# Projection stage re-pipelined: transposes one group ahead, a second ScalarE copy in place of the XT store DMA, and reordered loads and stores on the sync queue

A Trainium2 kernel in raw Bass, reviewed for correctness before it was run.

## The reference

~~~python
import numpy as np
import jax
import jax.numpy as jnp
def _softmax(x, axis=-1):
    return jax.nn.softmax(x, axis=axis)
def _gelu(x):
    return jax.nn.gelu(x, approximate=True)
def _silu(x):
    return jax.nn.silu(x)
def _sigmoid(x):
    return jax.nn.sigmoid(x)
def _layernorm(x, axis=-1, eps=1e-05):
    m = jnp.mean(x, axis=axis, keepdims=True)
    v = jnp.var(x, axis=axis, keepdims=True)
    return (x - m) / jnp.sqrt(v + eps)
def _scatter_add(tgt, idx, src, axis=0):
    return tgt.at[idx].add(src)
def _segment_sum(src, seg, n):
    return jax.ops.segment_sum(src, seg, n)
kernel_name = 'mk_prb_d1_jaxref_r4_d58d8e'
def setup_inputs(seed: int=0):
    np.random.seed(seed)
    _w = jnp.asarray
    def _L0_attn_setup():
        import jax, jax.numpy as jnp
        import numpy as np
        D_MODEL = 256
        N_HEADS = 16
        D_HEAD = D_MODEL // N_HEADS
        SEQ = 1024
        BATCH = 1
        key = jax.random.key(seed)
        kx, kq, kk, kv, ko = jax.random.split(key, 5)
        scale = (1.0 / D_MODEL) ** 0.5
        return {'x': jax.random.normal(kx, (BATCH, SEQ, D_MODEL), dtype=jnp.float32), 'W_Q': jax.random.normal(kq, (D_MODEL, D_MODEL), dtype=jnp.float32) * scale, 'W_K': jax.random.normal(kk, (D_MODEL, D_MODEL), dtype=jnp.float32) * scale, 'W_V': jax.random.normal(kv, (D_MODEL, D_MODEL), dtype=jnp.float32) * scale, 'W_o': jax.random.normal(ko, (D_MODEL, D_MODEL), dtype=jnp.float32) * scale}
    _L0_attn_in = _L0_attn_setup()
    def _L0_ffn_setup():
        import jax, jax.numpy as jnp
        import numpy as np
        E = 16
        F_C = 2.0
        D = 256
        I = 4 * D
        IS = 2 * D
        B, S = (4, 256)
        key = jax.random.key(seed)
        ks = jax.random.split(key, 8)
        w = 0.02
        return {'hidden_states': jax.random.normal(ks[0], (B, S, D), dtype=jnp.float32), 'gate_w': jax.random.normal(ks[1], (E, D), dtype=jnp.float32) * w, 'Wg': jax.random.normal(ks[2], (E, I, D), dtype=jnp.float32) * w, 'Wu': jax.random.normal(ks[3], (E, I, D), dtype=jnp.float32) * w, 'Wd': jax.random.normal(ks[4], (E, D, I), dtype=jnp.float32) * w, 'Sg': jax.random.normal(ks[5], (IS, D), dtype=jnp.float32) * w, 'Su': jax.random.normal(ks[6], (IS, D), dtype=jnp.float32) * w, 'Sd': jax.random.normal(ks[7], (D, IS), dtype=jnp.float32) * w}
    _L0_ffn_in = _L0_ffn_setup()
    _d = {'L0_attn_x': _L0_attn_in['x'], 'L0_attn_W_Q': _L0_attn_in['W_Q'], 'L0_attn_W_K': _L0_attn_in['W_K'], 'L0_attn_W_V': _L0_attn_in['W_V'], 'L0_attn_W_o': _L0_attn_in['W_o'], 'L0_ffn_gate_w': _L0_ffn_in['gate_w'], 'L0_ffn_Wg': _L0_ffn_in['Wg'], 'L0_ffn_Wu': _L0_ffn_in['Wu'], 'L0_ffn_Wd': _L0_ffn_in['Wd'], 'L0_ffn_Sg': _L0_ffn_in['Sg'], 'L0_ffn_Su': _L0_ffn_in['Su'], 'L0_ffn_Sd': _L0_ffn_in['Sd']}
    _x0 = _d['L0_attn_x']
    _d['L0_attn_x'] = jax.random.normal(jax.random.fold_in(jax.random.key(seed), 1), (1, 4096, 256), dtype=_x0.dtype)
    del _x0
    return _d
def reference(L0_attn_x, L0_attn_W_Q, L0_attn_W_K, L0_attn_W_V, L0_attn_W_o, L0_ffn_gate_w, L0_ffn_Wg, L0_ffn_Wu, L0_ffn_Wd, L0_ffn_Sg, L0_ffn_Su, L0_ffn_Sd):
    def _L0_attn_ref(x, W_Q, W_K, W_V, W_o):
        import jax, jax.numpy as jnp
        import numpy as np
        D_MODEL = 256
        N_HEADS = 16
        D_HEAD = D_MODEL // N_HEADS
        SEQ = 1024
        BATCH = 1
        B, S, _ = x.shape
        def heads(w):
            return (x @ w).reshape(B, S, N_HEADS, D_HEAD).transpose(0, 2, 1, 3)
        Q, K, V = (heads(W_Q), heads(W_K), heads(W_V))
        scores = jnp.einsum('bhqd,bhkd->bhqk', Q, K) / D_HEAD ** 0.5
        causal = jnp.triu(jnp.full((S, S), -jnp.inf, dtype=scores.dtype), k=1)
        scores = scores + causal
        probs = jax.nn.softmax(scores, axis=-1)
        out = jnp.einsum('bhqk,bhkd->bhqd', probs, V)
        out = out.transpose(0, 2, 1, 3).reshape(B, S, D_MODEL)
        return out @ W_o
    def _L0_ffn_ref(hidden_states, gate_w, Wg, Wu, Wd, Sg, Su, Sd):
        import jax, jax.numpy as jnp
        import numpy as np
        E = 16
        F_C = 2.0
        D = 256
        I = 4 * D
        IS = 2 * D
        B, S = (4, 256)
        b, s, d = hidden_states.shape
        T = b * s
        C = int(T * F_C / E)
        flat_x = hidden_states.reshape(T, d)
        logits = flat_x @ gate_w.T
        scores = jax.nn.softmax(logits, axis=-1).T
        topk_weight, topk_idx = jax.lax.top_k(scores, C)
        xg = flat_x[topk_idx]
        g = jnp.einsum('ecd,eid->eci', xg, Wg)
        u = jnp.einsum('ecd,eid->eci', xg, Wu)
        h = jax.nn.gelu(g, approximate=False) * u
        eo = jnp.einsum('eci,edi->ecd', h, Wd)
        eo = eo * topk_weight[..., None]
        flat_out = jnp.zeros_like(flat_x).at[topk_idx.reshape(-1)].add(eo.reshape(-1, d))
        out = flat_out.reshape(b, s, d)
        sg = hidden_states @ Sg.T
        su = hidden_states @ Su.T
        shared = jax.nn.gelu(sg, approximate=False) * su @ Sd.T
        return out + shared
    x = L0_attn_x
    xn = _layernorm(x, axis=-1)
    x = x + _L0_attn_ref(xn, L0_attn_W_Q, L0_attn_W_K, L0_attn_W_V, L0_attn_W_o) + _L0_ffn_ref(xn, L0_ffn_gate_w, L0_ffn_Wg, L0_ffn_Wu, L0_ffn_Wd, L0_ffn_Sg, L0_ffn_Su, L0_ffn_Sd)
    return x
_drawn_inputs = setup_inputs
def setup_inputs(seed=0):
    import zlib
    import numpy as np
    out = dict(_drawn_inputs(seed))
    spreads = {}
    factors = {'L0_ffn_gate_w': 8.0,
     'L0_ffn_Wg': 8.0,
     'L0_ffn_Wu': 8.0,
     'L0_ffn_Wd': 8.0,
     'L0_attn_W_Q': 8.0,
     'L0_attn_W_K': 8.0,
     'L0_attn_W_V': 8.0,
     'L0_attn_W_o': 8.0,
     'L0_ffn_Sg': 8.0,
     'L0_ffn_Su': 8.0,
     'L0_ffn_Sd': 8.0}
    for name, (base, spread) in spreads.items():
        noise = np.random.default_rng([zlib.crc32(name.encode()), seed]).standard_normal(out[name].shape)
        drawn = base * np.exp(spread * noise) if base else spread * noise
        out[name] = jnp.asarray(drawn.astype(out[name].dtype))
    for name, factor in factors.items():
        out[name] = (out[name] * factor).astype(out[name].dtype)
    return out
~~~

## The kernel before

This version passed the check below.

Parts that the change does not touch are left out, as marked.

~~~python
import concourse.bass as bass
from concourse import mybir
from contextlib import ExitStack
F32 = mybir.dt.float32
F32R = mybir.dt.float32r
BF16 = mybir.dt.bfloat16
I32 = mybir.dt.int32
U32 = mybir.dt.uint32
ACT = mybir.ActivationFunctionType
ALU = mybir.AluOpType
AX = mybir.AxisListType
P = 128
T = 4096
D = 256
DC = D // P
H = 16
DH = D // H
E = 16
CAP = 2 * T // E
IE = 4 * D
IS = 2 * D
NT = T // P
GT = 512
NG = T // GT
TG = GT // P
VW = 32
HG = 4
NHG = H // HG
TERMS = [(0, 0), (0, 1), (1, 0), (1, 1), (0, 2), (2, 0)]
KR = len(TERMS) * DH
KM = KR + 3
TW = D + E
NEG = -1e30
EPS = 1e-5
class Core:
    def __init__(self, nc, ctx):
        self.nc, self.ctx = nc, ctx
    def sb(self, name, shape, dt=F32):
        return self.ctx.enter_context(self.nc.sbuf_tensor(name, shape, dt))
    def bank(self, name, dt=F32, n=1):
        return self.ctx.enter_context(self.nc.psum_tensor(name, [P, 512 * n], dt))
    def sem(self, name):
        return self.ctx.enter_context(self.nc.semaphore(name))
# ... lines 44 to 53 left out
def wait_alone(k, eng, sem, value):
    eng.wait_ge(sem, value)
    eng.sem_inc(k.s_alone[eng.engine], 1)
def constants(nc, k):
    k.identf = k.sb("identf", [P, P])
    k.identb = k.sb("identb", [P, P], BF16)
    k.before = k.sb("before", [P, P], BF16)
# ... lines 61 to 64 left out
    s = k.sem("s_const")
    with nc.Block() as block:
        @block.gpsimd
        def _(eng):
            fills = [(k.identf, 0.0), (k.identb, 0.0), (k.onesf, 1.0), (k.onesb, 1.0), (k.before, 1.0),
                     (k.maskqk, 0.0), (k.maskkq, 0.0)]
            for buf, v in fills:
                eng.memset(buf[:, :], v).then_inc(s, 1)
            eng.wait_ge(s, len(fills))
            for buf, op, base, ch, st, fill in [
                (k.identf, ALU.not_equal, 0, 1, -1, 1.0),
                (k.identb, ALU.not_equal, 0, 1, -1, 1.0),
                (k.before, ALU.is_gt, 0, -1, 1, 0.0),
# ... lines 78 to 82 left out
def project(nc, k, x, wq, wk, wv, gate):
    ctx = ExitStack()
    c = Core(nc, ctx)
    with ctx:
        X = [c.sb(f"p_x{s}", [P, TG, D]) for s in range(2)]
        XN = [c.sb(f"p_xn{s}", [P, TG, D]) for s in range(2)]
        XS = [c.sb(f"p_xs{s}", [P, DC, GT]) for s in range(2)]
        WQK = c.sb("p_wqk", [P, 2, DC, D])
        WVG = c.sb("p_wvg", [P, DC, D + E])
        VP = [c.sb(f"p_v{s}", [P, TG, H, VW]) for s in range(2)]
        PTS = [c.sb(f"p_parts{s}", [P, 4, 3, GT], BF16) for s in range(2)]
        R = c.sb("p_rest", [P, 4, GT])
        ST = c.sb("p_st", [P, TG, 6])
        MV = c.sb("p_mv", [P, TG, 2])
        VE = c.sb("p_ve", [P, TG])
        SD = c.sb("p_sd", [P, TG])
        Y0 = c.sb("p_y0", [P, TG])
        Y1 = c.sb("p_y1", [P, TG])
        RS = c.sb("p_rs", [P, TG])
        pT = [c.bank(f"p_pt{n}") for n in range(2)]
        pV = [c.bank(f"p_pv{n}") for n in range(2)]
        pQ = [c.bank(f"p_pq{n}") for n in range(4)]
        s_w = c.sem("p_w")
        s_x = [c.sem(f"p_sx{s}") for s in range(2)]
        s_ve, s_sd, s_xn, s_dve = (c.sem(f"p_{n}") for n in ("ve", "sd", "xn_", "dve"))
        s_tab = c.sem("p_tab")
        s_tr, s_xs, s_qk, s_v, s_vev = (c.sem(f"p_{n}") for n in ("tr", "xs", "qk", "v", "vev"))
        s_hi, s_r, s_mid, s_lo = (c.sem(f"p_{n}") for n in ("hi", "r", "mid", "lo"))
        s_xt = [c.sem(f"p_xt{s}") for s in range(2)]
        s_vst = [c.sem(f"p_vst{s}") for s in range(2)]
        s_pst = [c.sem(f"p_pst{s}") for s in range(2)]
        s_vp = c.sem("p_vp")
        xg = x.rearrange("a (g k p) d -> (a g) p k d", k=TG, p=P)
        tabg = k.table.rearrange("(g k p) w -> g p k w", k=TG, p=P)
        vdg = k.vd.rearrange("(g k p) w -> g p k w", k=TG, p=P)
        with nc.Block() as block:
            @block.sync
            def _(eng):
                for s in range(2):
                    eng.dma_start(X[s][:, :, :], xg[s]).then_inc(s_x[s], 16)
                for n, w in enumerate((wq, wk)):
                    eng.dma_start(WQK[:, n, :, :], w.rearrange("(c p) n -> p c n", p=P)).then_inc(s_w, 16)
                eng.dma_start(WVG[:, :, 0:D], wv.rearrange("(c p) n -> p c n", p=P)).then_inc(s_w, 16)
                eng.dma_start(WVG[:, :, D:D + E], gate.rearrange("(c p) n -> p c n", p=P)).then_inc(s_w, 16)
                for s in range(2):
                    eng.sem_inc(s_xt[s], 16)
                def group(i, s, load):
                    g = 2 * i + s
                    if load:
                        wait_alone(k, eng, s_xn, g + 1)
                        eng.dma_start(X[s][:, :, :], xg[g + 2]).then_inc(s_x[s], 16)
                    wait_alone(k, eng, s_xn, g + 1)
                    eng.dma_start(tabg[g][:, :, 0:D], XN[s][:, :, :]).then_inc(s_tab, 16)
                    wait_alone(k, eng, s_xs, 2 * (g + 1) + 2)
                    eng.dma_start(k.XT[:, :, bass.ds(g * GT, GT)], XS[s][:, :, :]).then_inc(s_xt[s], 16)
                    wait_alone(k, eng, s_vev, 4 * (g + 1) + 2)
                    eng.dma_start(vdg[g], VP[s][:, :, :, :].rearrange("p k h w -> p k (h w)")).then_inc(s_vst[s], 16)
                    for m in range(4):
                        wait_alone(k, eng, s_lo, 4 * g + m + 1 + 4)
                        eng.dma_start(k.qkd[m // 2, :, (m % 2) * P:(m % 2 + 1) * P, bass.ds(g * GT, GT)]
                                      .rearrange("t r n -> r t n"), PTS[s][:, m, :, :]).then_inc(s_pst[s], 16)
                with eng.Fori(0, NG // 2 - 1) as i:
                    for s in range(2):
                        group(i, s, True)
                for s in range(2):
                    group(NG // 2 - 1, s, False)
                eng.wait_ge(s_tab, 16 * NG)
                for s in range(2):
                    eng.wait_ge(s_xt[s], 16 * (NG // 2) + 16)
                    eng.wait_ge(s_pst[s], 64 * (NG // 2) + 64)
                    eng.wait_ge(s_vst[s], 16 * (NG // 2) + 16)
            @block.vector
            def _(eng):
                ch = Chain(eng, s_dve)
                for s in range(2):
                    ch(eng.memset(VP[s][:, :, :, :], 0.0))
                for s in range(2):
                    ch(eng.memset(VP[s][:, :, :, DH:DH + 1], 1.0))
                base = ch.n
                NORM = TG + 1 + 5
                def norm(i, s):
                    g = 2 * i + s
                    eng.wait_ge(s_x[s], 16 * i + 16)
                    for t in range(TG):
                        last = eng.bn_stats(ST[:, t, :], X[s][:, t, :])
                        last.then_inc(s_dve, 1)
                    first = base + g * NORM
                    wait_alone(k, eng, s_dve, first + TG)
                    for t in range(TG):
                        last = eng.bn_aggr(MV[:, t, :], ST[:, t, :])
                    last.then_inc(s_dve, 1)
                    eng.wait_ge(s_dve, first + TG + 1)
                    eng.tensor_scalar(VE[:, :], MV[:, :, 1], EPS, None, ALU.add).then_inc(s_ve, 1)
                    eng.wait_ge(s_sd, g + 1)
                    n = [first + TG + 1]
                    def link(ins):
                        n[0] += 1
                        ins.then_inc(s_dve, 1)
                        eng.wait_ge(s_dve, n[0])
                    link(eng.reciprocal(Y0[:, :], SD[:, :]))
                    link(eng.tensor_tensor(Y1[:, :], Y0[:, :], Y0[:, :], ALU.mult))
                    link(eng.tensor_tensor(Y1[:, :], Y1[:, :], VE[:, :], ALU.mult))
                    link(eng.tensor_scalar(Y1[:, :], Y1[:, :], -0.5, 1.5, ALU.mult, ALU.add))
                    link(eng.tensor_tensor(RS[:, :], Y0[:, :], Y1[:, :], ALU.mult))
                    for t in range(TG):
                        last = eng.tensor_scalar(XN[s][:, t, :], X[s][:, t, :], MV[:, t, 0:1], RS[:, t:t + 1],
                                                 ALU.subtract, ALU.mult)
                        if t == TG - 1:
                            last.then_inc(s_xn, 1)
                def evacuate(i, s):
                    g = 2 * i + s
                    eng.wait_ge(s_vst[s], 16 * i + 16)
                    for t in range(TG):
                        eng.wait_ge(s_v, 4 * g + t + 1)
                        ps = pV[t % 2]
                        eng.tensor_copy(k.SC[:, :, bass.ds(4 * g + t, 1)].rearrange("p e o -> p (e o)"),
                                        ps[:, D:D + E])
                        eng.tensor_copy(VP[s][:, t, :, 0:DH],
                                        ps[:, 0:D].rearrange("p (h d) -> p h d", h=H)).then_inc(s_vev, 1)
                    for m in range(4):
                        eng.wait_ge(s_hi, 4 * g + m + 1)
                        eng.wait_ge(s_lo, 4 * g + m + 1)
                        eng.scalar_tensor_tensor(out=R[:, m, :], in0=pQ[m][:, :], scalar=0.25 if m < 2 else 1.0,
                                                 in1=PTS[s][:, m, 0, :], op0=ALU.mult,
                                                 op1=ALU.subtract).then_inc(s_r, 1)
                for s in range(2):
                    eng.sem_inc(s_vst[s], 16)
                norm(0, 0)
                norm(0, 1)
                with eng.Fori(0, NG // 2 - 1) as i:
                    for s in range(2):
                        g = 2 * i + s
                        eng.wait_ge(s_tr, g + 1)
                        eng.wait_ge(s_tab, 16 * g + 16)
                        norm(i + 1, s)
                        evacuate(i, s)
                for s in range(2):
                    evacuate(NG // 2 - 1, s)
            @block.scalar
            def _(eng):
                for s in range(2):
                    eng.sem_inc(s_pst[s], 64)
                def root(g):
                    eng.wait_ge(s_ve, g + 1)
                    eng.activation(SD[:, :], VE[:, :], ACT.Sqrt).then_inc(s_sd, 1)
                def group(i, s, ahead):
                    g = 2 * i + s
                    eng.wait_ge(s_tr, g + 1)
                    eng.wait_ge(s_xt[s], 16 * i + 16)
                    for d in range(DC):
                        eng.copy(XS[s][:, d, :], pT[d][:, :]).then_inc(s_xs, 1)
                    if ahead:
                        root(g + 2)
                    eng.wait_ge(s_pst[s], 64 * i + 64)
                    for m in range(4):
                        eng.wait_ge(s_qk, 4 * g + m + 1)
                        eng.mul(PTS[s][:, m, 0, :], pQ[m][:, :], 0.25 if m < 2 else 1.0).then_inc(s_hi, 1)
                    for m in range(4):
                        eng.wait_ge(s_r, 4 * g + m + 1 + 4)
                        eng.copy(PTS[s][:, m, 1, :], R[:, m, :]).then_inc(s_mid, 1)
                root(0)
                root(1)
                with eng.Fori(0, NG // 2 - 1) as i:
                    for s in range(2):
                        group(i, s, True)
                for s in range(2):
                    group(NG // 2 - 1, s, False)
            @block.gpsimd
            def _(eng):
                eng.sem_inc(s_lo, 4)
                def group(i, s):
                    g = 2 * i + s
                    for m in range(4):
                        eng.wait_ge(s_mid, 4 * g + m + 1)
                        eng.tensor_tensor(PTS[s][:, m, 2, :], R[:, m, :], PTS[s][:, m, 1, :],
                                          ALU.subtract).then_inc(s_lo, 1)
                with eng.Fori(0, NG // 2) as i:
                    for s in range(2):
                        group(i, s)
            @block.tensor
            def _(eng):
                eng.sem_inc(s_xs, 2)
                eng.sem_inc(s_vev, 2)
                eng.sem_inc(s_r, 4)
                eng.wait_ge(s_w, 64)
                with eng.Fori(0, NG // 2) as i:
                    for s in range(2):
                        g = 2 * i + s
                        eng.wait_ge(s_xn, g + 1)
                        eng.wait_ge(s_xs, 2 * g + 2)
                        for d in range(DC):
                            for t in range(TG):
                                last = eng.transpose(pT[d][:, t * P:(t + 1) * P], XN[s][:, t, d * P:(d + 1) * P],
                                                     k.identf[:, :])
                        last.then_inc(s_tr, 1)
                        eng.wait_ge(s_xs, 2 * (g + 1) + 2)
                        for t in range(TG):
                            eng.wait_ge(s_vev, 4 * g + t + 1)
                            for d in range(DC):
                                last = eng.matmul(pV[t % 2][:, 0:D + E], XS[s][:, d, t * P:(t + 1) * P],
                                                  WVG[:, d, :], start=d == 0, stop=d == DC - 1)
                            last.then_inc(s_v, 1)
                        for m in range(4):
                            eng.wait_ge(s_r, 4 * g + m + 1)
                            for d in range(DC):
                                last = eng.matmul(pQ[m][:, :], WQK[:, m // 2, d, (m % 2) * P:(m % 2 + 1) * P],
                                                  XS[s][:, d, :], start=d == 0, stop=d == DC - 1)
                            last.then_inc(s_qk, 1)
class Scores:
    def __init__(self, k):
        self.k = k
        k.TH = k.sb("r_th", [P, E], I32)
        k.BIT = k.sb("r_bit", [P, E], I32)
        k.CAND = k.sb("r_cand", [P, E], I32)
        k.GE = k.sb("r_ge", [P, E, NT], BF16)
        k.CN = k.sb("r_cn", [P, E])
        k.MK = k.sb("r_mk", [P, E], I32)
        k.RUN = k.sb("r_run", [P, E, NT])
        k.IOTA = k.sb("r_iota", [P, 32])
        k.PCOL = k.sb("r_pcol", [P, 1])
        k.TROW = k.sb("r_trow", [P, NT])
        k.ZB = k.sb("r_zb", [P, 512], BF16)
        k.s_cn = k.sem("r_scn")
        k.s_bis = k.sem("r_bis")
        self.MX = k.sb("r_mx", [P, NT])
        self.ST = k.sb("r_st", [P, NT, E])
        self.s_d, self.s_lg, self.s_exp, self.s_dq, self.s_st, self.s_io = (
            k.sem(f"r_{n}") for n in ("d", "lg", "exp", "dq", "sst", "io"))
    def gpsimd(self, eng):
        k = self.k
        eng.iota(k.IOTA[:, :], [[1, 32]], base=0, channel_multiplier=0, allow_small_or_imprecise_dtypes=True)
        eng.iota(k.PCOL[:, :], [[1, 1]], base=0, channel_multiplier=1, allow_small_or_imprecise_dtypes=True)
        eng.iota(k.TROW[:, :], [[P, NT]], base=0, channel_multiplier=0, allow_small_or_imprecise_dtypes=True)
        eng.memset(k.ZB[:, :], 0.0)
        eng.memset(k.RUN[:, :, :], 1.0).then_inc(self.s_io, 1)
# ... lines 318 to 322 left out
    def sync(self, eng):
        eng.wait_ge(self.s_st, 1)
        eng.dma_start(self.k.table.rearrange("(t p) w -> p t w", p=P)[:, :, D:TW],
                      self.ST[:, :, :]).then_inc(self.s_dq, 16)
    def vector(self, eng):
# ... lines 328 to 347 left out
class Lists:
# ... lines 349 to 369 left out
    def slots_dve(self, eng, banks):
# ... lines 371 to 390 left out
        ch(eng.tensor_copy(flat(self.LO), flat(self.LOI)))
        eng.sem_inc(self.s_slot, 1)
        eng.sem_inc(self.s_ohf, 2)
    def slots_pe(self, eng, banks, acc):
        k, flat = self.k, lambda b: b[:, :, :].rearrange("p e t -> p (e t)")
        for n, (ps, w, m) in enumerate(zip(banks, (k.onesb, k.before) * 2, (self.ABV,) * 2 + (self.EQU,) * 2)):
            eng.wait_ge(self.s_msk, n // 2 + 1)
            last = eng.matmul(ps[:, :], w[:, :], flat(m), start=True, stop=True)
        last.then_inc(self.s_pre, 1)
        eng.matmul(acc[:, :], k.ZB[:, 0:P], k.ZB[:, :], start=True, stop=False, skip_group_check=True)
        eng.wait_ge(self.s_slot, 1)
    def rows_dve(self, eng, t, s):
        k = self.k
        eng.wait_ge(self.s_ohf, t + 1)
        eng.tensor_tensor(self.ONE[s][:, :, :], k.IOTA[:, None, 0:16].to_broadcast([P, E, 16]),
                          self.HI[:, :, bass.ds(t, 1)].to_broadcast([P, E, 16]), ALU.is_equal).then_inc(self.s_one, 1)
        eng.tensor_tensor(self.OLO[s][:, :, :], k.IOTA[:, None, :].to_broadcast([P, E, 32]),
                          self.LO[:, :, bass.ds(t, 1)].to_broadcast([P, E, 32]), ALU.is_equal)
        eng.wait_ge(self.s_one, t + 1)
        eng.tensor_scalar(self.OHI[s][:, :, 0, :], self.ONE[s][:, :, :], k.PCOL[:, 0:1], None, ALU.mult)
        eng.tensor_scalar(self.OHI[s][:, :, 1, :], self.ONE[s][:, :, :], k.TROW[:, bass.ds(t, 1)], None,
                          ALU.mult).then_inc(self.s_oh, 1)
    def rows_pe(self, eng, t, s, acc):
        eng.wait_ge(self.s_oh, t + 1)
        for q in range(E // 4):
            last = eng.matmul(acc[:, q * P:(q + 1) * P],
                              self.OHI[s][:, 4 * q:4 * q + 4, :, :].rearrange("p e a b -> p (e a b)"),
                              self.OLO[s][:, 4 * q:4 * q + 4, :].rearrange("p e l -> p (e l)"),
                              start=False, stop=False, skip_group_check=True)
        last.then_inc(self.s_ohf, 1)
    def finish_pe(self, eng, acc, out):
        k = self.k
        eng.matmul(acc[:, :], k.ZB[:, 0:P], k.ZB[:, :], start=False, stop=True,
                   skip_group_check=True).then_inc(self.s_acc, 1)
        eng.wait_ge(self.s_idf, 1)
        v = self.IDF[:, :].rearrange("p (q m) -> p q m", m=P)
        for f in range(4):
            for a in range(2):
                col = 32 * f + 16 * a
                last = eng.matmul(out[0:16, f * P:(f + 1) * P], k.identf[:, col:col + 16],
                                  v[:, :, f * 32:(f + 1) * 32], start=a == 0, stop=a == 1)
        last.then_inc(self.s_fin, 1)
# ... lines 433 to 443 left out
def attend(nc, k):
    ctx = ExitStack()
    c = Core(nc, ctx)
    NQ = T // GT
    NB = TG
    NKB = T // P
    BLOCKS = [NB * (j + 1) for j in range(NQ)]
    BEFORE = [sum(BLOCKS[:j]) for j in range(NQ)]
    ALL = sum(BLOCKS)
    with ctx:
        KT = c.sb("a_k", [KM, HG, T], BF16)
        QT = [c.sb(f"a_q{n}", [KM, HG, GT], BF16) for n in range(5)]
        V = c.sb("a_v", [P, NKB, HG * VW])
        PR = [c.sb(f"a_p{n}", [P, HG, GT]) for n in range(2)]
        MP = [c.sb(f"a_mp{n}", [P, HG * NB, NQ]) for n in range(2)]
        NM = [c.sb(f"a_nm{n}", [P, HG * NB]) for n in range(2)]
        R1 = c.sb("a_r1", [HG * NB, P])
        NB3 = [c.sb(f"a_nb{n}", [HG * NB, 3, P], BF16) for n in range(5)]
        OT = [c.sb(f"a_ot{n}", [P, GT]) for n in range(2)]
        RD = [c.sb(f"a_rd{n}", [P, NB, HG]) for n in range(2)]
        AN = [c.sb(f"a_an{n}", [P, NB, HG * DH]) for n in range(2)]
# ... lines 465 to 474 left out
        SLOT = [0, 1, 2, 3, 0, 1, 2, 4]
        FETCH = [7, 4, 5, 6, 3, 0, 1, 2]
# ... lines 477 to 480 left out
        AHEAD = 3
        START = 8
        BITS = 32 // NHG
        RATE, LAST_RATE = 5.4, 5.4
        SPAN = 5
        UNITS = {t: [("unit", t) + u for u in units(t)] for t in range(NQ)}
# ... lines 487 to 513 left out
        PLAN = plan()
        TAIL = [("out", NQ - 1)]
        USES = [u for ls in PLAN for u in ls] + TAIL
        PER = len(USES)
        FIRST = [u for t in range(AHEAD) for u in UNITS[t] + [("max", t)]]
        F = len(FIRST)
# ... lines 520 to 524 left out
        def fetch_q(eng, g, j):
            for n, (tq, _) in enumerate(TERMS):
                eng.dma_start(QT[SLOT[j]][n * DH:(n + 1) * DH, :, :],
                              qv[0, tq, :, bass.ds(g * HG, HG), j * GT:(j + 1) * GT]).then_inc(s_q[SLOT[j]], 16)
        def fetch_kv(eng, g, n):
            for m, (_, tk) in enumerate(TERMS):
                eng.dma_start(KT[m * DH:(m + 1) * DH, :, n * GT:(n + 1) * GT],
                              qv[1, tk, :, bass.ds(g * HG, HG), n * GT:(n + 1) * GT]).then_inc(s_kv[n], 16)
            eng.dma_start(V[:, n * NB:(n + 1) * NB, :],
                          vv[:, n * NB:(n + 1) * NB, bass.ds(g * HG * VW, HG * VW)]).then_inc(s_kv[n], 16)
        KV = 16 * (len(TERMS) + 1)
        QS = 16 * len(TERMS)
        def store_rows(eng, g, j):
            wait_alone(k, eng, s_mf, g * PER + F + USES.index(("out", j)) + 1 + 3)
            eng.dma_start(av[:, j * NB:(j + 1) * NB, bass.ds(g * HG * DH, HG * DH)],
                          AN[j % 2][:, :, :]).then_inc(s_as[j % 2], 16)
        def store_max(eng, g, t):
# ... lines 542 to 545 left out
            for n in range(3):
                eng.dma_start(QT[SLOT[t]][KR + n:KR + n + 1, :, :].rearrange("o h n -> o (h n)"),
                              NB3[SLOT[t]][:, n, :]).then_inc(s_nq[SLOT[t]], 16)
        with nc.Block() as block:
            @block.sync
            def _(eng):
# ... lines 552 to 558 left out
                for n in range(2):
                    eng.sem_inc(s_as[n], 16)
                with eng.Fori(0, NHG) as g:
                    nxt = (g + 1) % NHG
                    for j in range(NQ):
# ... lines 564 to 593 left out
            def _(eng):
                def use(g, n, u):
# ... lines 596 to 619 left out
                    else:
# ... lines 621 to 625 left out
                        eng.tensor_tensor(AN[j % 2][:, :, :].rearrange("p b (h d) -> p b h d", h=HG), v[:, :, :, 0:DH],
                                          RD[j % 2][:, :, :, None].to_broadcast([P, NB, HG, DH]),
                                          ALU.mult).then_inc(s_mf, 1)
                def rows(g, n, u):
                    if u[0] == "unit" and u[1:] == (u[1],) + units(u[1])[-1]:
                        j = u[1]
                        eng.wait_ge(s_mf, (g * PER + F if g is not None else 0) + n + 1 + 3)
                        eng.tensor_reduce(NM[j % 2][:, :], MP[j % 2][:, :, 0:j + 1], AX.X, ALU.max,
                                          negate=True).then_inc(s_nm, 1)
                soft.vector(eng)
                for n, u in enumerate(FIRST):
                    use(None, n, u)
                    rows(None, n, u)
                with eng.Fori(0, NHG) as g:
                    for n, u in enumerate(USES):
                        use(g, n, u)
                        rows(g, n, u)
            @block.scalar
            def _(eng):
                soft.scalar(eng)
                with eng.Fori(0, NHG) as g:
                    n = 0
                    for j in range(NQ):
# ... lines 649 to 657 left out
                        eng.wait_ge(s_pv, g * ALL + n + 2)
                        eng.copy(OT[j % 2][:, :], pO[:, :]).then_inc(s_ev, 1)
            @block.tensor
            def _(eng):
                def use(g, n, u):
# ... lines 663 to 669 left out
                    if u[0] == "unit":
                        _, j, h, r, kc = u
                        w = GT if kc < j else (r + 1) * P
                        q = QT[SLOT[j]][0:KR, h, r * P:(r + 1) * P]
                        last = eng.matmul(ps[:, 0:w], q, KT[0:KR, h, kc * GT:kc * GT + w], start=True, stop=kc < j)
                        if kc == j:
                            last = eng.matmul(ps[:, w - P:w], k.identb[:, :], k.maskqk[:, :], start=False, stop=True)
                    elif u[0] == "bit":
                        eng.wait_ge(k.s_cn, g * BITS + u[1] + 1)
                        last = eng.matmul(ps[:, 0:E], k.onesf[:, :], k.CN[:, :], start=True, stop=True)
                    elif u[0] == "max":
                        eng.wait_ge(s_nm, turned(g, u[1]) + 1)
                        last = eng.transpose(ps[0:HG * NB, 0:P], NM[u[1] % 2][:, :], k.identf[:, :])
                    else:
                        eng.wait_ge(s_ev, g * NQ + u[1] + 2)
                        for r in range(NB):
                            last = eng.transpose(ps[:, r * P:(r + 1) * P], OT[u[1] % 2][:, r * P:(r + 1) * P],
                                                 k.identf[:, :])
                    last.then_inc(s_mb, 1)
                def operands(g, j):
                    eng.wait_ge(s_q[SLOT[j]], QS * filled(g, j))
                    eng.wait_ge(s_kv[j], KV * (g + 1))
                eng.sem_inc(s_mf, 3)
                eng.sem_inc(s_pv, 2)
                eng.sem_inc(s_ex, 2)
                eng.sem_inc(s_ev, 1)
                eng.wait_ge(s_one, 1)
                for n, u in enumerate(FIRST):
                    use(None, n, u)
                with eng.Fori(0, NHG) as g:
                    n = [0]
                    blk = 0
                    def scores(j, b, blk, a):
                        off = max(0, b - NB * j) * P
                        eng.wait_ge(s_ex, g * 2 * ALL + 2 * blk + a - 2 + 1 + 2)
                        for h in (2 * a, 2 * a + 1):
                            col = (h % 2) * GT
                            last = eng.matmul(pS[a][:, col + off:col + GT], KT[0:KM, h, b * P:(b + 1) * P],
                                              QT[SLOT[j]][0:KM, h, off:GT], start=True, stop=b < NB * j)
                            if b >= NB * j:
                                last = eng.matmul(pS[a][:, col + off:col + off + P], k.identb[:, :],
                                                  k.maskkq[:, :], start=False, stop=True)
                        last.then_inc(s_st, 1)
                    def product(j, b, blk):
# ... lines 714 to 717 left out
                        for h in range(HG):
                            last = eng.matmul(pO[h * VW:(h + 1) * VW, off:GT], V[:, b, h * VW:(h + 1) * VW],
                                              PR[b % 2][:, h, off:GT], start=b == 0, stop=b == NB * j + NB - 1,
                                              skip_group_check=True)
                        last.then_inc(s_pv, 1)
                    def beside(us):
# ... lines 724 to 741 left out
class Network:
# ... lines 743 to 763 left out
    def up(self, eng, n, ic, wg, wu, rhs):
# ... lines 765 to 768 left out
        last.then_inc(self.s_gu, 1)
    def rows(self, eng, lhs, rhs, first=False, last=False):
        for t in range(TG):
            ins = eng.matmul(self.pO[t // 2][:, (t % 2) * D:(t % 2 + 1) * D], lhs(t), rhs,
                             start=first and t % 2 == 0, stop=last, skip_group_check=True)
        return ins
    def down(self, eng, n, s, ic, wd, first, last):
        eng.wait_ge(self.s_h, n * self.IC + ic + 1 + 2)
        ins = self.rows(eng, lambda t: self.HT[s][:, ic, t * P:(t + 1) * P], wd(ic), first, last)
        if last:
            ins.then_inc(self.s_o, 1)
def mix(nc, k, x, wo, sg, su, sd, out):
    ctx = ExitStack()
    c = Core(nc, ctx)
    IC = IS // P
    with ctx:
        net = Network(c, "m", IC)
        WG = c.sb("m_wg", [P, DC, IS])
        WU = c.sb("m_wu", [P, DC, IS])
        WD = c.sb("m_wd", [P, IC, D])
        WO = c.sb("m_wo", [P, DC, D])
        X = [c.sb(f"m_x{s}", [P, TG, D]) for s in range(2)]
        A = [c.sb(f"m_a{s}", [P, TG, D]) for s in range(2)]
        AT = [c.sb(f"m_at{s}", [P, DC, GT]) for s in range(2)]
        O = [c.sb(f"m_o{s}", [P, TG, D]) for s in range(2)]
        pT = c.bank("m_pt")
        pI = c.bank("m_pi")
        lists = Lists(c, k)
# ... lines 797 to 800 left out
        s_t, s_at = (c.sem(f"m_{n}") for n in ("t", "sat"))
        xg = x.rearrange("a (g k p) d -> (a g) p k d", k=TG, p=P)
        og = out.rearrange("a (g k p) d -> (a g) p k d", k=TG, p=P)
        ag = k.attn.rearrange("(g k p) d -> g p k d", k=TG, p=P)
        with nc.Block() as block:
            @block.sync
            def _(eng):
                def fetch(g, s):
                    eng.dma_start(A[s][:, :, :], ag[g]).then_inc(s_in[s], 16)
                    eng.dma_start(X[s][:, :, :], xg[g]).then_inc(s_in[s], 16)
                fetch(0, 0)
                for buf, w in ((WG, sg), (WU, su), (WD, sd), (WO, wo)):
                    eng.dma_start(buf[:, :, :], w.rearrange("(c p) n -> p c n", p=P)).then_inc(s_w, 16)
                fetch(1, 1)
                for s in range(2):
                    eng.sem_inc(s_out[s], 16)
                def store(i, s):
                    wait_alone(k, eng, net.s_oe, TG * (2 * i + s + 1) + TG)
# ... lines 819 to 826 left out
                for s in range(2):
                    eng.wait_ge(s_out[s], 16 * (NG // 2 + 1))
            @block.scalar
            def _(eng):
                with eng.Fori(0, NG // 2) as i:
                    for s in range(2):
                        g = 2 * i + s
                        def rows(d):
                            if d < DC:
                                eng.wait_ge(s_t, DC * g + d + 1)
                                eng.copy(AT[s][:, d, :], pT[:, :]).then_inc(s_at, 1)
                        net.act(eng, g, rows)
            @block.vector
# ... lines 840 to 884 left out
def experts(nc, k, wg, wu, wd, out):
    ctx = ExitStack()
    c = Core(nc, ctx)
    IC = IE // P
    AHEAD = 3
    HIGH, LOW = 0, 1
    PAIRS = [(HIGH, HIGH), (HIGH, LOW), (LOW, HIGH)]
    with ctx:
        WGU = [c.sb(f"e_wgu{s}", [P, 2, DC, IE]) for s in range(2)]
        WD = [c.sb(f"e_wd{s}", [P, IC, D]) for s in range(2)]
        WGUP = c.sb("e_wgup", [P, IC, 2, 2 * DC, P], F32R)
        WDP = c.sb("e_wdp", [P, IC, 2, D], F32R)
        XG = [[c.sb(f"e_x{s}{t}", [P, TW]) for t in range(TG)] for s in range(2)]
        XT = [c.sb(f"e_xt{s}", [P, DC, 2, GT], F32R) for s in range(2)]
        G = [c.sb(f"e_g{n}", [P, GT]) for n in range(2)]
        HF = [c.sb(f"e_hf{n}", [P, GT]) for n in range(2)]
        HP = [c.sb(f"e_hp{n}", [P, 2, GT], F32R) for n in range(4)]
        W4 = [c.sb(f"e_w{s}", [P, TG]) for s in range(2)]
        Y = [[c.sb(f"e_y{s}{t}", [P, D]) for t in range(TG)] for s in range(2)]
        IG = [c.sb(f"e_ig{s}", [P, TG], U32) for s in range(2)]
        IY = [c.sb(f"e_iy{s}", [P, TG], U32) for s in range(2)]
# ... lines 906 to 922 left out
        def gate_up(s, ic):
            return WGU[s][:, :, :, ic * P:(ic + 1) * P].rearrange("p w c n -> p (w c) n")
        def ahead(i, s, ic):
            if ic + AHEAD < IC:
                return i, s, ic + AHEAD
            return i + s, 1 - s, ic + AHEAD - IC
        with nc.Block() as block:
# ... lines 930 to 981 left out
            def _(eng):
                def high_gate_up(i, s, ic):
# ... lines 984 to 986 left out
                    eng.wait_ge(s_dn, m + 1)
                    eng.copy(WGUP[:, ic, HIGH, :, :], gate_up(s, ic)).then_inc(s_guh, 1)
                def high_down(i, s, ic):
                    eng.copy(WDP[:, ic, HIGH, :], WD[s][:, ic, :]).then_inc(s_dh, 1)
                def tokens(e, s, d):
                    if d == 0:
                        eng.wait_ge(s_t, e + 1)
                    eng.copy(XT[s][:, d, HIGH, :], pT[d][:, :]).then_inc(s_xh, 1)
                for n in range(AHEAD):
                    high_gate_up(0, 0, n)
# ... lines 997 to 999 left out
                with eng.Fori(0, E // 2) as i:
                    for s in range(2):
                        e = 2 * i + s
                        for ic in range(IC):
# ... lines 1004 to 1008 left out
                            eng.wait_ge(s_h, m + 1 + 2)
                            eng.copy(HP[ic % 4][:, HIGH, :], HF[ic % 2][:, :]).then_inc(s_hh, 1)
                            high_down(*ahead(i, s, ic))
                            if ic == IC - 2:
# ... lines 1013 to 1061 left out
            def _(eng):
                def turn(i, e, s):
                    eng.wait_ge(s_g[s], 64 * i + 64)
                    eng.wait_ge(s_xl, DC * e + DC)
# ... lines 1066 to 1109 left out
def program(nc, x, wq, wk, wv, wo, gate, wg, wu, wd, sg, su, sd, out):
    with ExitStack() as ctx:
        k = Core(nc, ctx)
        k.table = nc.dram_tensor("gather_table", (T, TW), F32, kind="Internal").ap()
        k.qkd = nc.dram_tensor("qk_parts", (2, 3, D, T), BF16, kind="Internal").ap()
        k.vd = nc.dram_tensor("v_padded", (T, H * VW), F32, kind="Internal").ap()
        k.attn = nc.dram_tensor("attention", (T, D), F32, kind="Internal").ap()
        k.idx = nc.dram_tensor("tokens_of_experts", (E, CAP), U32, kind="Internal").ap()
# ... lines 1118 to 1129 left out
def kernel(**inputs):
# ... lines 1131 to 1150 left out
    args = [nc.dram_tensor("in_" + n, a.shape, mybir.dt.from_np(a.dtype), kind="ExternalInput").ap()
            for n, a in laid.items()]
    out = nc.dram_tensor("out", (1, T, D), F32, kind="ExternalOutput").ap()
# ... lines 1154 to 1157 left out
~~~

## The change

The change lets the projection stage overlap neighbouring groups. TensorE transposes group g+1 between the value and query/key matmuls of group g, and ScalarE evacuates that transpose before it splits group g. The transposed activations now reach `k.XT` through a second ScalarE copy out of PSUM instead of a DMA from `XS`. On the sync queue, the X loads and gather-table stores are issued earlier, and VectorE empties the value banks before it normalises the group two ahead.

~~~diff
--- before.py
+++ after.py
@@ -105,11 +105,10 @@
         s_w = c.sem("p_w")
         s_x = [c.sem(f"p_sx{s}") for s in range(2)]
         s_ve, s_sd, s_xn, s_dve = (c.sem(f"p_{n}") for n in ("ve", "sd", "xn_", "dve"))
         s_tab = c.sem("p_tab")
-        s_tr, s_xs, s_qk, s_v, s_vev = (c.sem(f"p_{n}") for n in ("tr", "xs", "qk", "v", "vev"))
+        s_tr, s_xs, s_xt, s_qk, s_v, s_vev = (c.sem(f"p_{n}") for n in ("tr", "xs", "sxt", "qk", "v", "vev"))
         s_hi, s_r, s_mid, s_lo = (c.sem(f"p_{n}") for n in ("hi", "r", "mid", "lo"))
-        s_xt = [c.sem(f"p_xt{s}") for s in range(2)]
         s_vst = [c.sem(f"p_vst{s}") for s in range(2)]
         s_pst = [c.sem(f"p_pst{s}") for s in range(2)]
         s_vp = c.sem("p_vp")
         xg = x.rearrange("a (g k p) d -> (a g) p k d", k=TG, p=P)
@@ -123,33 +122,36 @@
                 for n, w in enumerate((wq, wk)):
                     eng.dma_start(WQK[:, n, :, :], w.rearrange("(c p) n -> p c n", p=P)).then_inc(s_w, 16)
                 eng.dma_start(WVG[:, :, 0:D], wv.rearrange("(c p) n -> p c n", p=P)).then_inc(s_w, 16)
                 eng.dma_start(WVG[:, :, D:D + E], gate.rearrange("(c p) n -> p c n", p=P)).then_inc(s_w, 16)
-                for s in range(2):
-                    eng.sem_inc(s_xt[s], 16)
-                def group(i, s, load):
-                    g = 2 * i + s
-                    if load:
-                        wait_alone(k, eng, s_xn, g + 1)
-                        eng.dma_start(X[s][:, :, :], xg[g + 2]).then_inc(s_x[s], 16)
+                def load(g, s):
+                    wait_alone(k, eng, s_xn, g - 1)
+                    eng.dma_start(X[s][:, :, :], xg[g]).then_inc(s_x[s], 16)
+                def table(g, s):
                     wait_alone(k, eng, s_xn, g + 1)
                     eng.dma_start(tabg[g][:, :, 0:D], XN[s][:, :, :]).then_inc(s_tab, 16)
-                    wait_alone(k, eng, s_xs, 2 * (g + 1) + 2)
-                    eng.dma_start(k.XT[:, :, bass.ds(g * GT, GT)], XS[s][:, :, :]).then_inc(s_xt[s], 16)
+                def group(i, s, loads, tables):
+                    g = 2 * i + s
                     wait_alone(k, eng, s_vev, 4 * (g + 1) + 2)
                     eng.dma_start(vdg[g], VP[s][:, :, :, :].rearrange("p k h w -> p k (h w)")).then_inc(s_vst[s], 16)
+                    if loads:
+                        load(g + 3, 1 - s)
+                    if tables:
+                        table(g + 2, s)
                     for m in range(4):
                         wait_alone(k, eng, s_lo, 4 * g + m + 1 + 4)
                         eng.dma_start(k.qkd[m // 2, :, (m % 2) * P:(m % 2 + 1) * P, bass.ds(g * GT, GT)]
                                       .rearrange("t r n -> r t n"), PTS[s][:, m, :, :]).then_inc(s_pst[s], 16)
-                with eng.Fori(0, NG // 2 - 1) as i:
-                    for s in range(2):
-                        group(i, s, True)
-                for s in range(2):
-                    group(NG // 2 - 1, s, False)
+                table(0, 0)
+                load(2, 0)
+                table(1, 1)
+                with eng.Fori(0, NG // 2 - 2) as i:
+                    for s in range(2):
+                        group(i, s, True, True)
+                for n in range(NG - 4, NG):
+                    group(n // 2, n % 2, n + 3 < NG, n + 2 < NG)
                 eng.wait_ge(s_tab, 16 * NG)
                 for s in range(2):
-                    eng.wait_ge(s_xt[s], 16 * (NG // 2) + 16)
                     eng.wait_ge(s_pst[s], 64 * (NG // 2) + 64)
                     eng.wait_ge(s_vst[s], 16 * (NG // 2) + 16)
             @block.vector
             def _(eng):
@@ -188,9 +190,9 @@
                         last = eng.tensor_scalar(XN[s][:, t, :], X[s][:, t, :], MV[:, t, 0:1], RS[:, t:t + 1],
                                                  ALU.subtract, ALU.mult)
                         if t == TG - 1:
                             last.then_inc(s_xn, 1)
-                def evacuate(i, s):
+                def values(i, s):
                     g = 2 * i + s
                     eng.wait_ge(s_vst[s], 16 * i + 16)
                     for t in range(TG):
                         eng.wait_ge(s_v, 4 * g + t + 1)
@@ -198,8 +200,10 @@
                         eng.tensor_copy(k.SC[:, :, bass.ds(4 * g + t, 1)].rearrange("p e o -> p (e o)"),
                                         ps[:, D:D + E])
                         eng.tensor_copy(VP[s][:, t, :, 0:DH],
                                         ps[:, 0:D].rearrange("p (h d) -> p h d", h=H)).then_inc(s_vev, 1)
+                def rest(i, s):
+                    g = 2 * i + s
                     for m in range(4):
                         eng.wait_ge(s_hi, 4 * g + m + 1)
                         eng.wait_ge(s_lo, 4 * g + m + 1)
                         eng.scalar_tensor_tensor(out=R[:, m, :], in0=pQ[m][:, :], scalar=0.25 if m < 2 else 1.0,
@@ -211,28 +215,34 @@
                 norm(0, 1)
                 with eng.Fori(0, NG // 2 - 1) as i:
                     for s in range(2):
                         g = 2 * i + s
+                        values(i, s)
                         eng.wait_ge(s_tr, g + 1)
                         eng.wait_ge(s_tab, 16 * g + 16)
                         norm(i + 1, s)
-                        evacuate(i, s)
-                for s in range(2):
-                    evacuate(NG // 2 - 1, s)
+                        rest(i, s)
+                for s in range(2):
+                    values(NG // 2 - 1, s)
+                    rest(NG // 2 - 1, s)
             @block.scalar
             def _(eng):
                 for s in range(2):
                     eng.sem_inc(s_pst[s], 64)
                 def root(g):
                     eng.wait_ge(s_ve, g + 1)
                     eng.activation(SD[:, :], VE[:, :], ACT.Sqrt).then_inc(s_sd, 1)
-                def group(i, s, ahead):
-                    g = 2 * i + s
+                def rows(g, s):
                     eng.wait_ge(s_tr, g + 1)
-                    eng.wait_ge(s_xt[s], 16 * i + 16)
                     for d in range(DC):
                         eng.copy(XS[s][:, d, :], pT[d][:, :]).then_inc(s_xs, 1)
+                    for d in range(DC):
+                        eng.copy(k.XT[:, d, bass.ds(g * GT, GT)], pT[d][:, :]).then_inc(s_xt, 1)
+                def group(i, s, ahead, roots):
+                    g = 2 * i + s
                     if ahead:
+                        rows(g + 1, 1 - s)
+                    if roots:
                         root(g + 2)
                     eng.wait_ge(s_pst[s], 64 * i + 64)
                     for m in range(4):
                         eng.wait_ge(s_qk, 4 * g + m + 1)
@@ -241,13 +251,14 @@
                         eng.wait_ge(s_r, 4 * g + m + 1 + 4)
                         eng.copy(PTS[s][:, m, 1, :], R[:, m, :]).then_inc(s_mid, 1)
                 root(0)
                 root(1)
+                rows(0, 0)
                 with eng.Fori(0, NG // 2 - 1) as i:
                     for s in range(2):
-                        group(i, s, True)
-                for s in range(2):
-                    group(NG // 2 - 1, s, False)
+                        group(i, s, True, True)
+                for s in range(2):
+                    group(NG // 2 - 1, s, s == 0, False)
             @block.gpsimd
             def _(eng):
                 eng.sem_inc(s_lo, 4)
                 def group(i, s):
@@ -260,35 +271,43 @@
                     for s in range(2):
                         group(i, s)
             @block.tensor
             def _(eng):
-                eng.sem_inc(s_xs, 2)
+                eng.sem_inc(s_xt, 2)
                 eng.sem_inc(s_vev, 2)
                 eng.sem_inc(s_r, 4)
+                def turn(g, s):
+                    eng.wait_ge(s_xn, g + 1)
+                    eng.wait_ge(s_xt, 2 * g + 2)
+                    for d in range(DC):
+                        for t in range(TG):
+                            last = eng.transpose(pT[d][:, t * P:(t + 1) * P], XN[s][:, t, d * P:(d + 1) * P],
+                                                 k.identf[:, :])
+                    last.then_inc(s_tr, 1)
+                def group(i, s, ahead):
+                    g = 2 * i + s
+                    eng.wait_ge(s_xs, 2 * (g + 1))
+                    for t in range(TG):
+                        eng.wait_ge(s_vev, 4 * g + t + 1)
+                        for d in range(DC):
+                            last = eng.matmul(pV[t % 2][:, 0:D + E], XS[s][:, d, t * P:(t + 1) * P],
+                                              WVG[:, d, :], start=d == 0, stop=d == DC - 1)
+                        last.then_inc(s_v, 1)
+                    if ahead:
+                        turn(g + 1, 1 - s)
+                    for m in range(4):
+                        eng.wait_ge(s_r, 4 * g + m + 1)
+                        for d in range(DC):
+                            last = eng.matmul(pQ[m][:, :], WQK[:, m // 2, d, (m % 2) * P:(m % 2 + 1) * P],
+                                              XS[s][:, d, :], start=d == 0, stop=d == DC - 1)
+                        last.then_inc(s_qk, 1)
+                turn(0, 0)
                 eng.wait_ge(s_w, 64)
-                with eng.Fori(0, NG // 2) as i:
-                    for s in range(2):
-                        g = 2 * i + s
-                        eng.wait_ge(s_xn, g + 1)
-                        eng.wait_ge(s_xs, 2 * g + 2)
-                        for d in range(DC):
-                            for t in range(TG):
-                                last = eng.transpose(pT[d][:, t * P:(t + 1) * P], XN[s][:, t, d * P:(d + 1) * P],
-                                                     k.identf[:, :])
-                        last.then_inc(s_tr, 1)
-                        eng.wait_ge(s_xs, 2 * (g + 1) + 2)
-                        for t in range(TG):
-                            eng.wait_ge(s_vev, 4 * g + t + 1)
-                            for d in range(DC):
-                                last = eng.matmul(pV[t % 2][:, 0:D + E], XS[s][:, d, t * P:(t + 1) * P],
-                                                  WVG[:, d, :], start=d == 0, stop=d == DC - 1)
-                            last.then_inc(s_v, 1)
-                        for m in range(4):
-                            eng.wait_ge(s_r, 4 * g + m + 1)
-                            for d in range(DC):
-                                last = eng.matmul(pQ[m][:, :], WQK[:, m // 2, d, (m % 2) * P:(m % 2 + 1) * P],
-                                                  XS[s][:, d, :], start=d == 0, stop=d == DC - 1)
-                            last.then_inc(s_qk, 1)
+                with eng.Fori(0, NG // 2 - 1) as i:
+                    for s in range(2):
+                        group(i, s, True)
+                for s in range(2):
+                    group(NG // 2 - 1, s, s == 0)
 class Scores:
     def __init__(self, k):
         self.k = k
         k.TH = k.sb("r_th", [P, E], I32)
~~~

## The check

The check is the build for the chip, then a run in the instruction-level simulator with its race detector on. The run must end, and the outputs must be finite and agree with the reference within bounds. The ways it can end:

A. it passes
B. a data race: two accesses to the same memory (SBUF, PSUM or DRAM) that nothing orders, a PSUM bank conflict among them
C. a semaphore race: a wait that different increments can meet, or an increment or clear that is not ordered with a wait and can change what the wait sees
D. deadlock or hang: instructions wait on each other for ever, whether the build finds the cycle, the simulator stops, or the run times out
E. NaN or inf turns up in an output or on the way
F. wrong values: finite, but they differ from the reference by more than the check allows
G. a read of memory that was never written or still holds another tile's data, or an access out of bounds
H. the build refuses the kernel: no space, an operand or instruction that the hardware rules do not allow, or a check of the builder such as low-precision accumulation
I. the chip stops the program with an error

## The review, before the run

NG = 8, and g = 2i+s throughout.

**Trip counts.**
- Loads: 0 and 1 up front, then `load(2, 0)`, then g+3 for g = 0..4. Each of the 8 groups is loaded once.
- Tables: 0, 1, then g+2 for g = 0..5. Each is stored once.
- Roots, rows, turns and norms also cover 0..7 once each. Safe.

**pT banks.** `turn(g)` waits `s_xt >= 2*g+2`. That is the initial 2 plus both XT copies of rows 0..g-1. The XS copies come earlier on the same in-order engine. Safe, with no bank conflict.

**XS.** `rows(g+1, 1-s)` overwrites the buffer that group g-1's matmuls read. It waits `s_tr >= g+2`, and `turn(g+1)` follows those matmuls in PE order. The DMA reader of XS is gone. Safe.

**X.** `load(g+3, 1-s)` waits `s_xn >= g+2`, so norm(g+1) has finished with the buffer. `s_x` is kept per parity, so only one load is outstanding on each. Safe.

**VP, PTS, R, pV, pQ.** The counts with offsets 16, 64, 4 and 2 are unchanged. `s_vst` and `s_pst` are per parity, and each new group's stores follow the wait that consumed the previous group's on that parity. Safe.

**Deadlock.**
- VectorE in trip g needs pV(g), which needs rows(g) from ScalarE's previous group.
- norm(g+2) needs root(g+2), behind rows(g+1), behind `turn(g+1)`. That turn's own waits need only norm(g+1) and the XT copies of rows(g); in PE order it also follows group g's value matmuls.
- `load(g+2)` is issued in sync group g-1, before `table(g+1)`.
- No cycle found. The tail trips (g = 6, 7) drop rows, roots and turns consistently.

**k.XT as a ScalarE destination.** Its allocation is not shown. The `[P, DC, T]` indexing and the absence of an XT staging buffer in `mix` suggest SBUF. It is fp32, since the sync queue stored to it without a cast. A dynamic free offset is already used for `k.SC`.

**XN and `s_tab`: the least trusted place.** norm(g+2) overwrites `XN[s]`, which the DMA of `table(g)` reads. The wait meant for that DMA is `eng.wait_ge(s_tab, 16 * g + 16)`. `s_tab` is a single semaphore for both parities.

Before the change, `table(g+1)` came after the sync queue's `s_lo` waits for group g. Those depend on `evacuate(g)`, which follows VectorE's `s_tab` wait for g. So at most one table store was ever outstanding at that wait.

Now `table(0, 0)` and `table(1, 1)` are separated only by `wait_alone(k, eng, s_xn, g + 1)`. `s_xn` reaches 2 after the two prologue norms, before VectorE reaches its first `s_tab >= 16`. Both stores can be in flight, and each adds 16 in pieces. Table 1's increments can meet a wait meant for table 0.

This repeats in steady state. `table(g+2)` needs only `s_xn >= g+3`. norm(g+2) waited for just 16(g+1), which proves tables 0..g. Nothing proves `table(g+1)` complete when `table(g+2)` is issued. VectorE's next wait, 16(g+2), can therefore be met by a mix of tables g+1 and g+2 before it overwrites the XN that `table(g+1)` reads.

The Trainium skill's DMA page warns about this case: two DMAs in flight on one semaphore can satisfy a threshold early, and sharing a queue does not order their completions. The other streams that overlap (`s_x`, `s_vst`, `s_pst`) are split by parity; `s_tab` is not. The final `16 * NG` wait counts all stores and is fine.

In practice table(g) finishes long before the wait, so values would probably be right. A detector that reasons about ordering should still reject it.

**Numerics.** The arithmetic is unchanged. XT receives the same fp32 values from PSUM.

Chances: A 14%, B 7%, C 72%, D 2%, E 0.5%, F 1.5%, G 1%, H 1.5%, I 0.5%.

Forecast: C.

## The result

The version failed with a semaphore race.

~~~text
SemaphoreRace: DVE (I-13780) waits for semaphore $119 p_tab >= 16, which can be met by SP (I-96) (incremented it to 16) and also by SP (I-102) (incremented it to 32): on hardware the wait may pass after either.
~~~

## The repair

A later version passed the same check. Against the failing version:

~~~diff
--- before.py
+++ after.py
@@ -99,19 +99,19 @@
         Y0 = c.sb("p_y0", [P, TG])
         Y1 = c.sb("p_y1", [P, TG])
         RS = c.sb("p_rs", [P, TG])
         pT = [c.bank(f"p_pt{n}") for n in range(2)]
         pV = [c.bank(f"p_pv{n}") for n in range(2)]
         pQ = [c.bank(f"p_pq{n}") for n in range(4)]
         s_w = c.sem("p_w")
         s_x = [c.sem(f"p_sx{s}") for s in range(2)]
         s_ve, s_sd, s_xn, s_dve = (c.sem(f"p_{n}") for n in ("ve", "sd", "xn_", "dve"))
-        s_tab = c.sem("p_tab")
+        s_tab = [c.sem(f"p_tab{s}") for s in range(2)]
         s_tr, s_xs, s_xt, s_qk, s_v, s_vev = (c.sem(f"p_{n}") for n in ("tr", "xs", "sxt", "qk", "v", "vev"))
         s_hi, s_r, s_mid, s_lo = (c.sem(f"p_{n}") for n in ("hi", "r", "mid", "lo"))
         s_vst = [c.sem(f"p_vst{s}") for s in range(2)]
         s_pst = [c.sem(f"p_pst{s}") for s in range(2)]
         s_vp = c.sem("p_vp")
         xg = x.rearrange("a (g k p) d -> (a g) p k d", k=TG, p=P)
         tabg = k.table.rearrange("(g k p) w -> g p k w", k=TG, p=P)
         vdg = k.vd.rearrange("(g k p) w -> g p k w", k=TG, p=P)
         with nc.Block() as block:
@@ -122,19 +122,19 @@
                 for n, w in enumerate((wq, wk)):
                     eng.dma_start(WQK[:, n, :, :], w.rearrange("(c p) n -> p c n", p=P)).then_inc(s_w, 16)
                 eng.dma_start(WVG[:, :, 0:D], wv.rearrange("(c p) n -> p c n", p=P)).then_inc(s_w, 16)
                 eng.dma_start(WVG[:, :, D:D + E], gate.rearrange("(c p) n -> p c n", p=P)).then_inc(s_w, 16)
                 def load(g, s):
                     wait_alone(k, eng, s_xn, g - 1)
                     eng.dma_start(X[s][:, :, :], xg[g]).then_inc(s_x[s], 16)
                 def table(g, s):
                     wait_alone(k, eng, s_xn, g + 1)
-                    eng.dma_start(tabg[g][:, :, 0:D], XN[s][:, :, :]).then_inc(s_tab, 16)
+                    eng.dma_start(tabg[g][:, :, 0:D], XN[s][:, :, :]).then_inc(s_tab[s], 16)
                 def group(i, s, loads, tables):
                     g = 2 * i + s
                     wait_alone(k, eng, s_vev, 4 * (g + 1) + 2)
                     eng.dma_start(vdg[g], VP[s][:, :, :, :].rearrange("p k h w -> p k (h w)")).then_inc(s_vst[s], 16)
                     if loads:
                         load(g + 3, 1 - s)
                     if tables:
                         table(g + 2, s)
                     for m in range(4):
@@ -143,20 +143,20 @@
                                       .rearrange("t r n -> r t n"), PTS[s][:, m, :, :]).then_inc(s_pst[s], 16)
                 table(0, 0)
                 load(2, 0)
                 table(1, 1)
                 with eng.Fori(0, NG // 2 - 2) as i:
                     for s in range(2):
                         group(i, s, True, True)
                 for n in range(NG - 4, NG):
                     group(n // 2, n % 2, n + 3 < NG, n + 2 < NG)
-                eng.wait_ge(s_tab, 16 * NG)
-                for s in range(2):
+                for s in range(2):
+                    eng.wait_ge(s_tab[s], 16 * (NG // 2))
                     eng.wait_ge(s_pst[s], 64 * (NG // 2) + 64)
                     eng.wait_ge(s_vst[s], 16 * (NG // 2) + 16)
             @block.vector
             def _(eng):
                 ch = Chain(eng, s_dve)
                 for s in range(2):
                     ch(eng.memset(VP[s][:, :, :, :], 0.0))
                 for s in range(2):
                     ch(eng.memset(VP[s][:, :, :, DH:DH + 1], 1.0))
@@ -212,19 +212,19 @@
                 for s in range(2):
                     eng.sem_inc(s_vst[s], 16)
                 norm(0, 0)
                 norm(0, 1)
                 with eng.Fori(0, NG // 2 - 1) as i:
                     for s in range(2):
                         g = 2 * i + s
                         values(i, s)
                         eng.wait_ge(s_tr, g + 1)
-                        eng.wait_ge(s_tab, 16 * g + 16)
+                        eng.wait_ge(s_tab[s], 16 * i + 16)
                         norm(i + 1, s)
                         rest(i, s)
                 for s in range(2):
                     values(NG // 2 - 1, s)
                     rest(NG // 2 - 1, s)
             @block.scalar
             def _(eng):
                 for s in range(2):
                     eng.sem_inc(s_pst[s], 64)
~~~

## Why

**The fault.** `s_tab` is one semaphore for all eight gather-table stores, each issued by `eng.dma_start(tabg[g][:, :, 0:D], XN[s][:, :, :]).then_inc(s_tab, 16)`. VectorE relies on it before normalising group g+2 into the same `XN[s]`: `eng.wait_ge(s_tab, 16 * g + 16)`. The threshold is 16 only when g = 0, so the message concerns the first trip of VectorE's loop with i = 0, s = 0.

**The two increments.** After the first X loads and the weight loads, the sync queue now issues `table(0, 0)`, `load(2, 0)`, `table(1, 1)`. The strictest wait ahead of the second table store is `wait_alone(k, eng, s_xn, g + 1)` with g = 1. `s_xn` reaches 2 when VectorE has run `norm(0, 0)` and `norm(0, 1)`, and both stand before its loop. Both stores can therefore be in flight at VectorE's first `s_tab` wait.

`table(2)` cannot be the third candidate. It needs `s_xn >= 3`, which comes from the norm behind that wait. So "incremented it to 16" and "incremented it to 32" belong to the stores of groups 0 and 1.

**Why the earlier version was ordered.** There, the sync queue issued table(g+1) after group g's waits on `s_vev` and `s_lo`. Both counts come from VectorE's `evacuate(i, s)`, directly or through ScalarE and GpSimd. `evacuate` followed the `s_tab` wait for g, so table(g+1) could not start until that wait had passed.

By reading, hoisting the table stores on the sync queue is what broke this. Moving `values(i, s)` ahead of the wait removes the `s_vev` link. The `s_lo` link would still have held under the old queue order, because `rest(i, s)` stays behind the wait (not run).

**Later trips.** The same overlap returns. table(g+1) waits for `s_xn >= g + 2`; for g >= 1 it also stands behind the sync queue's `s_vev` wait for group g-1, and for g >= 2 behind its `s_lo` waits for group g-2. VectorE's share of all of these comes before its wait for g, so table(g+1) can be in flight there in every trip. The message shows only the first.

**The repair.** Four places change, and all belong to this fault.
- The semaphore becomes `s_tab = [c.sem(f"p_tab{s}") for s in range(2)]`.
- The store increments `s_tab[s]`.
- VectorE waits `eng.wait_ge(s_tab[s], 16 * i + 16)`, that is 16, 32 and 48 over its three trips.
- The closing wait becomes `16 * (NG // 2)` = 64 for each parity, matching four stores each. The old closing wait of `16 * NG` counted every store and was sound; it changes only because the semaphore is now a pair.

With the split, table(g+2) is the next store on `s_tab[s]` after table(g). It needs `s_xn >= g + 3`, produced by norm(g+2), which stands behind VectorE's wait on `s_tab[s]` for table(g). So each semaphore has at most one store outstanding, and each of VectorE's waits can be met only by the store that reads the `XN[s]` about to be overwritten. This cures the wait that either store could meet.

**What the repair leaves alone.** The one-ahead transposes, the ScalarE copies into `k.XT`, the reordered X loads and the split of `evacuate` are untouched by the repair, and the repaired version passes.

**Not settled.** No run shows XN actually overwritten during a store. No run tries the four changed places separately, or a repair that keeps one semaphore and delays the table stores instead.

## On a chip

The `s_tab` wait could pass early: the Trainium skill's page "DMA: Bandwidth & Descriptors" says a store's 16 arrives in parts from engines that finish independently, and that two DMAs in flight on one semaphore let a wait pass before the first has landed. That VectorE could then write group g+2 into `XN[s]` while table(g) still reads it does not follow: norm(g+2) first waits on `s_x[s]` for load(g+2), which the sync queue issues after table(g). This rests on that page and the code; how often the timing would let the `s_tab` wait pass early is not shown.

## The review in hindsight

The forecast was right. The deciding step was counting outstanding stores at the wait: `s_xn` reaches 2 "before VectorE reaches its first `s_tab >= 16`", so table 0 and table 1 share the semaphore in flight. The message names exactly that wait and two SP increments.

Two flaws stand out. The review says the wait for 16(g+1) "proves tables 0..g", which its own argument denies: with table(g+1) also in flight on the same semaphore, that count proves no particular store complete. "In practice table(g) finishes long before the wait" rests on nothing measured.

A smaller point is that the review credits only the `s_lo` waits with the old ordering. The `s_vev` wait, earlier in the same queue, already gave it; the change removed that link by moving `values(i, s)` ahead of the `s_tab` wait.

## What to carry to other kernels

When DMAs are issued earlier to gain overlap, recount for each completion semaphore how many transfers can be outstanding at every wait below the final total. For each such wait, check what holds the next transfer back until the previous one has landed; that link may run through another engine's later work, as it did here through the consumer's. If a double-buffered transfer can overlap its neighbour, give each buffer its own semaphore, restate the thresholds per buffer, the closing wait included, and recount the transfers that can be outstanding on each new semaphore.
